# A change to a kernel

A Trainium2 kernel in Tile for eight cores. Each change is traced through the code before it is run; then its result is given, and at the end why.

## The inputs

From the reference program:

~~~python
kernel_name = 'mk_xattn_ffn_d1_seqx_r4_84614f'
~~~

The reference program's inputs, by name, type and shape, before any split over the cores:

~~~text
x: bfloat16 [8, 512, 512]
ctx_512: bfloat16 [8, 64, 128]
L0_xattn_Wq: bfloat16 [512, 512]
L0_xattn_Wkv_expand: bfloat16 [1024, 128]
L0_xattn_Wout: bfloat16 [512, 512]
L0_ffn_router_w: bfloat16 [8, 512]
L0_ffn_wg: bfloat16 [8, 512, 256]
L0_ffn_wu: bfloat16 [8, 512, 256]
L0_ffn_wd: bfloat16 [8, 256, 512]
L0_ffn_sg_w: bfloat16 [512, 256]
L0_ffn_sg_b: bfloat16 [256]
L0_ffn_su_w: bfloat16 [512, 256]
L0_ffn_su_b: bfloat16 [256]
L0_ffn_sd_w: bfloat16 [256, 512]
L0_ffn_sd_b: bfloat16 [512]
~~~

## The kernel

This version passes the check below.

~~~python
import concourse.bass as bass
import concourse.tile as tile
from concourse import mybir
from concourse.libnrt import PhysicalAddress, get_dma_mask_from_physical, logical_to_physical_core_id
from concourse.masks import make_identity
BF = mybir.dt.bfloat16
F32 = mybir.dt.float32
U32 = mybir.dt.uint32
ALU = mybir.AluOpType
ACT = mybir.ActivationFunctionType
AX = mybir.AxisListType
EXPERTS = 8
NEG = -1.0e30
def input_shard_spec():
    cores = ("core_a", "core_b", "hbm")
    return {"x": (cores, None, None), "ctx_512": (cores, None, None)}
def kernel(tc, ins, outs):
    nc = tc.nc
    ins = {k: v[:] for k, v in ins.items()}
    out = outs[0][:]
    ctxs = []
    def pool(cm):
        p = cm.__enter__()
        ctxs.append(cm)
        return p
    const = pool(tc.sbuf_pool(name="const", bufs=1))
    work = pool(tc.sbuf_pool(name="work", bufs=2))
    small = pool(tc.sbuf_pool(name="small", bufs=4))
    ps = pool(tc.psum_pool(name="ps", bufs=8))
    def bank(shape, dt=F32):
        return ps.tile(shape, dt, name="bank", tag="bank")
    xt = const.tile([128, 4, 512], BF, name="xt")
    ctxT = const.tile([128, 2, 64], BF, name="ctxT")
    wkvT = const.tile([128, 1, 1024], BF, name="wkvT")
    wqT = const.tile([128, 4, 512], BF, name="wqT", tag="wqT")
    woT = const.tile([128, 4, 512], BF, name="woT")
    for c in (0, 1):
        nc.sync.dma_start(out=xt[:, c, :], in_=ins["x"][0, c * 128:(c + 1) * 128, :])
    nc.sync.dma_start_transpose(out=wqT[:], in_=ins["L0_xattn_Wq"])
    nc.sync.dma_start_transpose(out=wkvT[:], in_=ins["L0_xattn_Wkv_expand"])
    nc.sync.dma_start_transpose(out=ctxT[:, 0:1, :], in_=ins["ctx_512"][0])
    for c in (2, 3):
        nc.sync.dma_start(out=xt[:, c, :], in_=ins["x"][0, c * 128:(c + 1) * 128, :])
    nc.sync.dma_start_transpose(out=woT[:], in_=ins["L0_xattn_Wout"])
    rw_n = const.tile([8, 512], BF, name="rw_n")
    nc.sync.dma_start(out=rw_n[:], in_=ins["L0_ffn_router_w"])
    NE = EXPERTS + 1
    wgA = const.tile([128, NE, 4, 256], BF, name="wgA")
    wuA = const.tile([128, NE, 4, 256], BF, name="wuA")
    wdA = const.tile([128, NE, 2, 512], BF, name="wdA")
    wg, wu, wd = ([w[:, e] for e in range(NE)] for w in (wgA, wuA, wdA))
    sgb = const.tile([128, 2], BF, name="sgb")
    sub = const.tile([128, 2], BF, name="sub")
    sdb = const.tile([128, 512], BF, name="sdb")
    for e in [8] + list(range(8)):
        g_s = ins["L0_ffn_sg_w"] if e == 8 else ins["L0_ffn_wg"][e]
        u_s = ins["L0_ffn_su_w"] if e == 8 else ins["L0_ffn_wu"][e]
        d_s = ins["L0_ffn_sd_w"] if e == 8 else ins["L0_ffn_wd"][e]
        nc.sync.dma_start(out=wg[e][:], in_=g_s.rearrange("(c p) i -> p c i", p=128))
        nc.sync.dma_start(out=wu[e][:], in_=u_s.rearrange("(c p) i -> p c i", p=128))
        nc.sync.dma_start(out=wd[e][:], in_=d_s.rearrange("(c p) h -> p c h", p=128))
        if e == 8:
            with nc.allow_non_contiguous_dma("bias columns"):
                nc.sync.dma_start(out=sgb[:], in_=ins["L0_ffn_sg_b"].rearrange("(c p) -> p c", p=128))
                nc.sync.dma_start(out=sub[:], in_=ins["L0_ffn_su_b"].rearrange("(c p) -> p c", p=128))
            nc.sync.dma_start(out=sdb[:], in_=ins["L0_ffn_sd_b"].rearrange("(a h) -> a h", a=1).to_broadcast([128, 512]))
    E = mybir.EngineType
    ctxs.append(tc.manual_schedule(engines={E.PE, E.Activation, E.DVE, E.Pool}))
    ctxs[-1].__enter__()
    ident = const.tile([128, 128], BF, name="ident")
    make_identity(nc, ident[:])
    half = const.tile([128, 1], F32, name="half")
    nc.gpsimd.memset(half[:], -0.5)
    junk = const.tile([128, 512], BF, name="junk")
    warm = const.tile([128, 512], BF, name="warm")
    nc.vector.memset(warm[:], 0.0)
    kbd = const.tile([128, 4, 4, 64], BF, name="kbd")
    nc.vector.memset(kbd[:], 0.0)
    vbd = const.tile([128, 8, 66], BF, name="vbd")
    nc.vector.memset(vbd[:], 0.0)
    mrow = const.tile([128, 512], BF, name="mrow")
    nc.vector.memset(mrow[:], 0.0)
    mask_t = const.tile([128, 8, 64], BF, name="mask_t")
    nc.gpsimd.memset(mask_t[:], 0.0)
    nc.gpsimd.affine_select(out=mask_t[:], in_=mask_t[:], compare_op=ALU.is_ge, fill=NEG, base=0,
                            pattern=[[0, 8], [-1, 64]], channel_multiplier=1)
    sel = const.tile([128, 8, 2, 64], BF, name="sel")
    nc.gpsimd.memset(sel[:], 0.0)
    nc.gpsimd.memset(vbd[0:64, :, 64:65], 1.0)
    nc.gpsimd.memset(vbd[64:128, :, 65:66], 1.0)
    def mm(o, l, r, start=True, stop=True):
        nc.tensor.matmul(o, lhsT=l, rhs=r, start=start, stop=stop)
    wb = bank([128, 512])
    for i in range(9):
        mm(wb[:], warm[:, 0:128], warm[:])
    def ln_bn(src):
        st = small.tile([128, 6], F32, name="st")
        nc.vector.bn_stats(out=st[:], in_=src)
        return st
    def ln_stats(src, st=None, neg=None):
        st = st or ln_bn(src)
        mv = small.tile([128, 2], F32, name="mv")
        nc.vector.bn_aggr(out=mv[:], in_=st[:])
        rs = small.tile([128, 1], F32, name="rs")
        nc.vector.tensor_scalar_add(rs[:], mv[:, 1:2], 1e-5)
        if neg is not None:
            nc.gpsimd.tensor_scalar_mul(neg[:], mv[:, 0:1], -1.0)
        nc.gpsimd.tensor_tensor(out=rs[:], in0=rs[:], in1=half[:], op=ALU.pow)
        return mv, rs
    def ln_norm(src, dst, s):
        nc.vector.tensor_scalar(out=dst, in0=src, scalar1=s[0][:, 0:1], scalar2=s[1][:], op0=ALU.subtract, op1=ALU.mult)
    def ln_sum_act(src):
        sm = small.tile([128, 1], F32, name="sm")
        nc.scalar.activation(junk[:], src, ACT.Identity, accum_out=sm[:])
        nm = small.tile([128, 1], F32, name="nm")
        nc.gpsimd.tensor_scalar_mul(nm[:], sm[:], -1.0 / 512)
        return nm
    def ln_sq_act(src, nm):
        sq = small.tile([128, 1], F32, name="sq")
        nc.scalar.activation(junk[:], src, ACT.Square, bias=nm[:], accum_out=sq[:])
        nc.gpsimd.tensor_scalar(out=sq[:], in0=sq[:], scalar1=1.0 / 512, scalar2=1e-5, op0=ALU.mult, op1=ALU.add)
        nc.gpsimd.tensor_tensor(out=sq[:], in0=sq[:], in1=half[:], op=ALU.pow)
        return sq
    def ln_norm_act(src, dst, nm, rs):
        nb = small.tile([128, 1], F32, name="nb")
        nc.gpsimd.tensor_tensor(out=nb[:], in0=nm[:], in1=rs[:], op=ALU.mult)
        nc.scalar.activation(dst, src, ACT.Identity, bias=nb[:], scale=rs[:])
    def tpose(src, n=4):
        tp = bank([128, 4, 128], BF)
        for h in range(n):
            nc.tensor.transpose(tp[:, h, :], src(h), ident[:])
        return tp
    vec, act = nc.vector.tensor_copy, nc.scalar.copy
    SL, SP, NT = 56, 64, 96
    xhT = const.tile([128, 4, 512], BF, name="xhT")
    xh = [const.tile([128, 512], BF, name=f"xh{c}", tag=f"xh{c}") for c in range(4)]
    qT = const.tile([128, 4, 512], BF, name="qT", tag="qT")
    pT = const.tile([128, 8, 512], BF, name="pT", tag="pT")
    anT = const.tile([128, 4, 512], BF, name="anT")
    x1 = const.tile([128, 4, 512], F32, name="x1")
    x2 = const.tile([128, 4, 512], BF, name="x2")
    x2T = const.tile([128, 4, 512], BF, name="x2T")
    s1, s2, nmax, ans, opb, stb, shb, avb, scb, qpb, gub = ({} for _ in range(11))
    def xh_t(c, eng):
        tp = tpose(lambda h: xh[c][:, h * 128:(h + 1) * 128])
        eng(xhT[:, :, c * 128:(c + 1) * 128], tp[:])
    def xh_n(c):
        ln_norm(xt[:, c, :], xh[c][:], s1[c])
    def tk(hf):
        return slice(hf * 256, hf * 256 + 256)
    def q_part(hf, i, o):
        if o == 0:
            qpb[hf, i] = bank([128, 2, 256])
        oc = 2 * i + o
        for h in range(4):
            mm(qpb[hf, i][:, o, :], wqT[:, h, oc * 128:(oc + 1) * 128], xhT[:, h, tk(hf)], h == 0, h == 3)
    def q_out(hf, i, eng):
        eng(qT[:, 2 * i:2 * i + 2, tk(hf)], qpb.pop((hf, i))[:])
    def q_mm(hf, i, eng):
        q_part(hf, i, 0)
        q_part(hf, i, 1)
        q_out(hf, i, eng)
    def q_chunk(c, ocs, eng=None):
        if ocs[0] == 0:
            qpb[c] = bank([128, 4, 128])
        for oc in ocs:
            for h in range(4):
                mm(qpb[c][:, oc, :], wqT[:, h, oc * 128:(oc + 1) * 128], xhT[:, h, c * 128:(c + 1) * 128], h == 0, h == 3)
        if eng:
            eng(qT[:, :, c * 128:(c + 1) * 128], qpb.pop(c)[:])
    def scores(c, hf):
        if hf == 0:
            nmax[c] = small.tile([128, 16], BF, name="nmax")
        sp = bank([128, 8, 64])
        flat = sp[:].rearrange("p a b -> p (a b)")
        for o in range(2):
            oc = 2 * hf + o
            mm(flat[:, o * 256:(o + 1) * 256], qT[:, oc, c * 128:(c + 1) * 128],
               kbd[:, oc].rearrange("p a b -> p (a b)"), o == 0, (o == 1 and c > 0))
        if c == 0:
            mm(flat, ident[:], mask_t[:].rearrange("p a b -> p (a b)"), False, True)
        scb[c, hf] = sp
    def s_max(c, hf):
        sp = scb.pop((c, hf))
        nc.vector.tensor_reduce(out=nmax[c][:, 8 * hf:8 * hf + 8], in_=sp[:], axis=AX.X, op=ALU.max, negate=True)
    def nmax_t(hf, eng):
        tp = bank([16, 2, 128], BF)
        for j in range(2):
            nc.tensor.transpose(tp[:, j, :], nmax[2 * hf + j][:], ident[:])
        eng(mrow[0:16, tk(hf)], tp[:].rearrange("p a b -> p (a b)"))
    def st_main(hf, k):
        sp = stb[hf, k] = bank([128, 2, 256])
        for j in range(2):
            mm(sp[:, j, :], kbd[:, k, 2 * j:2 * j + 2, :].rearrange("p a b -> p (a b)"), qT[:, k, tk(hf)], j == 0, False)
    def st_fin(hf, k):
        sp = stb.pop((hf, k))
        for j in range(2):
            mm(sp[:, j, :], sel[:, 2 * k + j].rearrange("p a b -> p (a b)"), mrow[:, tk(hf)], False, j == 1)
        nc.scalar.activation(pT[:, 2 * k:2 * k + 2, tk(hf)], sp[:], ACT.Exp)
    def av_mm(c, hf):
        ap_ = avb[c, hf] = bank([128, 4, 66])
        for g in range(4):
            mm(ap_[:, g, :], pT[:, 4 * hf + g, c * 128:(c + 1) * 128], vbd[:, 4 * hf + g, :])
    def av_dv(c0, hf):
        rcs = [small.tile([128, 4, 2], F32, name="rc") for _ in range(2)]
        for j in range(2):
            nc.vector.reciprocal(rcs[j][:], avb[c0 + j, hf][:, :, 64:66])
        for j in range(2):
            an = small.tile([128, 4, 2, 32], BF, name="an")
            nc.vector.tensor_tensor(out=an[:], in0=avb.pop((c0 + j, hf))[:, :, 0:64].rearrange("p g (j d) -> p g j d", j=2),
                                    in1=rcs[j][:].unsqueeze(3).to_broadcast([128, 4, 2, 32]), op=ALU.mult)
            ans[c0 + j, hf] = an[:].rearrange("p g j d -> p (g j d)")
    def av(c0, hf):
        av_mm(c0, hf)
        av_mm(c0 + 1, hf)
        av_dv(c0, hf)
    def an_t(c, hf, eng):
        tp = bank([128, 2, 128], BF)
        for o in range(2):
            nc.tensor.transpose(tp[:, o, :], ans[c, hf][:, o * 128:(o + 1) * 128], ident[:])
        eng(anT[:, 2 * hf:2 * hf + 2, c * 128:(c + 1) * 128], tp[:])
    def o_mm(c):
        op_ = opb[c] = bank([128, 512])
        if c < 2:
            mm(op_[:], ident[:], xt[:, c, :], True, False)
        for o in range(4):
            mm(op_[:], anT[:, o, c * 128:(c + 1) * 128], woT[:, o, :], c >= 2 and o == 0, o == 3)
        if c >= 2:
            nc.vector.tensor_tensor(out=x1[:, c, :], in0=op_[:], in1=xt[:, c, :], op=ALU.add)
    def o_stats(c):
        s2[c] = ln_stats(opb[c][:] if c < 2 else x1[:, c, :])
    def o_norm(c):
        ln_norm(x1[:, c, :], x2[:, c, :], s2[c])
    def x1_copy(c):
        act(x1[:, c, :], opb[c][:])
    def x1_bias(c):
        nc.gpsimd.tensor_tensor(out=x1[:, c, :], in0=x1[:, c, :], in1=sdb[:], op=ALU.add)
    def x2_t(c, eng):
        tp = tpose(lambda h: x2[:, c, h * 128:(h + 1) * 128])
        eng(x2T[:, :, c * 128:(c + 1) * 128], tp[:])
    lpb, msk, comb, lgs = {}, {}, {}, {}
    def rout(hf):
        lpb[hf] = bank([128, 2, 8])
        for j in range(2):
            c = 2 * hf + j
            for h in range(4):
                mm(lpb[hf][:, j, :], x2T[:, h, c * 128:(c + 1) * 128], rwT[:, h, :], h == 0, h == 3)
    def top2(hf):
        lg = lpb[hf]
        top = small.tile([128, 2, 8], F32, name="top")
        idx = small.tile([128, 2, 8], U32, name="idx")
        for j in range(2):
            nc.vector.max(out=top[:, j, :], in_=lg[:, j, :])
        for j in range(2):
            nc.vector.max_index(out=idx[:, j, :], in_max=top[:, j, :], in_values=lg[:, j, :])
        m0 = small.tile([128, 2, 8], F32, name="m0")
        m1 = small.tile([128, 2, 8], F32, name="m1")
        msk[hf] = small.tile([128, 2, 8], BF, name="msk")
        comb[hf] = small.tile([128, 2, 8], BF, name="comb")
        i8 = iota8[:].unsqueeze(1).to_broadcast([128, 2, 8])
        nc.vector.tensor_tensor(out=m0[:], in0=i8, in1=idx[:, :, 0:1].to_broadcast([128, 2, 8]), op=ALU.is_equal)
        nc.vector.tensor_tensor(out=m1[:], in0=i8, in1=idx[:, :, 1:2].to_broadcast([128, 2, 8]), op=ALU.is_equal)
        nc.vector.tensor_tensor(out=msk[hf][:], in0=m0[:], in1=m1[:], op=ALU.add)
    posms = const.tile([128, 4, 8], BF, name="posms")
    P = [const.tile([128, SP, 8], BF, name=f"P{c}", tag=f"xh{c}") for c in range(4)]
    Wa = const.tile([128, 4, 2, 8, 32], BF, name="Wa")
    def prefix(hf):
        pp = bank([128, 24])
        mm(pp[:, 0:16], tri[:], msk[hf][:].rearrange("p c e -> p (c e)"), True, False)
        mm(pp[:, 16:24], triK[:], msk[hf][:, 1, :], False, False)
        mm(pp[:, 16:24], onesK[:], msk[hf][:, 0, :], False, True)
        nc.vector.scalar_tensor_tensor(out=posms[:, 2 * hf:2 * hf + 2, :], in0=msk[hf][:], scalar=-200.0,
                                       in1=pp[:, 0:16].rearrange("p (c e) -> p c e", c=2), op0=ALU.mult, op1=ALU.add)
        posm1 = posms[:, 2 * hf + 1, :]
        nc.vector.scalar_tensor_tensor(out=posm1, in0=pp[:, 16:24], scalar=-1024.0 * NT, in1=posm1, op0=ALU.add, op1=ALU.max)
    def onehot(c):
        nc.vector.tensor_tensor(out=P[c][:], in0=(iota_s, iota_r)[c % 2][:], in1=posms[:, c, :].unsqueeze(1).to_broadcast([128, SP, 8]),
                                op=ALU.is_equal)
    def combs(hf):
        nc.vector.tensor_tensor(out=comb[hf][:], in0=msk[hf][:], in1=lpb[hf][:], op=ALU.mult)
    def overs(hf):
        nc.vector.scalar_tensor_tensor(out=over[:, 2 * hf:2 * hf + 2, :], in0=posms[:, 2 * hf:2 * hf + 2, :],
                                       scalar=float(SL - 200), in1=msk[hf][:], op0=ALU.is_ge, op1=ALU.mult)
    def weigh(hf):
        for j in range(2):
            c = 2 * hf + j
            nc.gpsimd.tensor_tensor(out=Wa[:, c].rearrange("t w e s -> t w s e"), in0=P[c][:].rearrange("t (w s) e -> t w s e", w=2),
                                    in1=comb[hf][:, j, :].unsqueeze(1).unsqueeze(1).to_broadcast([128, 2, 32, 8]), op=ALU.mult)
    over = const.tile([128, 4, 8], BF, name="over")
    cover = const.tile([128, 8, 4], F32, name="cover")
    ones_c = const.tile([128, 1], BF, name="ones_c")
    flag = const.tile([1, 1], mybir.dt.int32, name="flag")
    def overflow_sum():
        fb = bank([1, 32])
        mm(fb[:], ones_c[:], over[:].rearrange("p c e -> p (c e)"))
        nc.vector.tensor_reduce(out=flag[:], in_=fb[:], axis=AX.X, op=ALU.max)
    def overflow_experts():
        _, (n,) = nc.values_load_multi_w_load_instructions(
            flag[0:1, 0:1], engines=(E.PE, E.Activation, E.DVE, E.Pool, E.SP), min_val=0, max_val=128, bass_reorder=False)
        with tc.If(n > 0):
            for hf in range(2):
                nc.vector.tensor_tensor(out=cover[:, :, 2 * hf:2 * hf + 2].rearrange("p e c -> p c e"),
                                        in0=over[:, 2 * hf:2 * hf + 2, :], in1=comb[hf][:], op=ALU.mult)
            hd = const.tile([128, 3, 512], BF, name="hd", tag="pT")
            gp = bank([128, 512])
            up = bank([128, 512])
            with tc.For_i(0, EXPERTS, 1) as e:
                for ic in range(2):
                    for b, w in ((gp, wgA), (up, wuA)):
                        for h in range(4):
                            mm(b[:], w[:, bass.ds(e, 1), h, ic * 128:(ic + 1) * 128].rearrange("p a i -> p (a i)"), x2T[:, h, :],
                               h == 0, h == 3)
                    nc.scalar.activation(hd[:, 2, :], gp[:], ACT.Silu)
                    nc.vector.tensor_tensor(out=hd[:, ic, :], in0=up[:], in1=hd[:, 2, :], op=ALU.mult)
                for c in range(4):
                    yb = (gp, up)[c % 2]
                    for ic in range(2):
                        mm(yb[:], hd[:, ic, c * 128:(c + 1) * 128],
                           wdA[:, bass.ds(e, 1), ic, :].rearrange("p a i -> p (a i)"), ic == 0, ic == 1)
                    nc.vector.scalar_tensor_tensor(out=x1[:, c, :], in0=yb[:],
                                                   scalar=cover[:, bass.ds(e, 1), c:c + 1].rearrange("p a c -> p (a c)"),
                                                   in1=x1[:, c, :], op0=ALU.mult, op1=ALU.add)
    sbf = const.tile([128, 4], F32, name="sbf")
    hs = const.tile([128, 2, 512], BF, name="hs")
    def sh_mm(hf, ic, parts=(0, 1)):
        if 0 in parts:
            shb[hf, ic] = bank([128, 2, 256])
        gp = shb[hf, ic]
        for b in parts:
            for h in range(4):
                mm(gp[:, b, :], (wg, wu)[b][8][:, h, ic * 128:(ic + 1) * 128], x2T[:, h, tk(hf)], h == 0, h == 3)
    def sh_act(hf, ic):
        gp = shb.pop((hf, ic))
        sg = work.tile([128, 256], BF, name="sgs")
        nc.scalar.activation(sg[:], gp[:, 0, :], ACT.Silu, bias=sbf[:, ic:ic + 1])
        nc.vector.scalar_tensor_tensor(out=hs[:, ic, tk(hf)], in0=gp[:, 1, :], scalar=sbf[:, 2 + ic:3 + ic], in1=sg[:],
                                       op0=ALU.add, op1=ALU.mult)
    XgT = [const.tile([128, 4, 8, NT], BF, name=f"XgT{h}") for h in range(2)]
    hT = [const.tile([128, 2, 8, NT], BF, name=f"hT{h}") for h in range(2)]
    WT = const.tile([128, 4, 4, 128], BF, name="WT", tag="qT")
    Y = const.tile([128, 2, 3, 2, 512], BF, name="Y")
    def dispatch(hf, eh, engs):
        es = slice(4 * eh, 4 * eh + 4)
        for h in range(4):
            bk = bank([128, 4, NT])
            for c, lo, hi in ((0, 0, SL), (1, NT - SL, SL), (1, SL, NT)):
                r0 = c * (NT - SP)
                if hi > lo:
                    mm(bk[:, :, lo:hi].rearrange("p e s -> p s e"), x2[:, 2 * hf + c, h * 128:(h + 1) * 128],
                       P[2 * hf + c][:, lo - r0:hi - r0, es], c == 0, hi == NT)
            engs[h](XgT[hf][:, h, es, :], bk[:])
    def gu_mm(hf, p, k):
        b, w = gub[hf, p, k] = bank([128, 2, 2, NT]), (wg, wu)[k]
        for j in range(2):
            for ic in range(2):
                for h in range(4):
                    mm(b[:, j, ic, :], w[2 * p + j][:, h, ic * 128:(ic + 1) * 128],
                       XgT[hf][:, h, 2 * p + j], h == 0, h == 3)
    def gu_act(hf, p):
        sg = work.tile([128, 2, 2, NT], BF, name="sg")
        nc.scalar.activation(sg[:], gub[hf, p, 0][0][:], ACT.Silu)
        nc.vector.tensor_tensor(out=hT[hf][:, :, 2 * p:2 * p + 2, :].rearrange("q i j n -> q j i n"),
                                in0=gub[hf, p, 1][0][:], in1=sg[:], op=ALU.mult)
    def gate_up(hf, p):
        gu_mm(hf, p, 0)
        gu_mm(hf, p, 1)
        gu_act(hf, p)
    def down(hf, k, q, eng, lo=0, hi=512):
        down_y(hf, k, q, eng, lo, hi, down_mm(hf, k, q, lo, hi))
    def down_y(hf, k, q, eng, lo, hi, yb):
        eng(Y[:, hf, k, q, lo:hi], yb[:])
    def down_mm(hf, k, q, lo=0, hi=512):
        yb = bank([128, hi - lo])
        for ic in range(2):
            for j in range(4):
                mm(yb[32 * j:32 * j + 32, :], hT[hf][:, ic, 4 * q + j, 32 * k:32 * k + 32], wd[4 * q + j][:, ic, lo:hi], ic == 0, ic == 1)
        return yb
    def w_t(c, eng):
        tp = bank([128, 4, 128], BF)
        for i in range(4):
            nc.tensor.transpose(tp[:, i, :], Wa[:, c, i // 2, 4 * (i % 2):4 * (i % 2) + 4, :].rearrange("t e s -> t (e s)"), ident[:])
        eng(WT[:, c], tp[:])
    pieces = [(0, 0, 512), (1, 0, 512), (2, 0, 256), (3, 0, 256), (2, 256, 512), (3, 256, 512)]
    res = [const.tile([128, hi - lo], BF, name=f"res{i}") for i, (c, lo, hi) in enumerate(pieces)]
    obs = {}
    def comb_grp(i, g, stop=False):
        c, lo, hi = pieces[i]
        mm(obs[i][:], WT[:, c, g, :], Y[:, c // 2, c % 2 + g // 2, g % 2, lo:hi], False, stop)
    def comb_a(i):
        c, lo, hi = pieces[i]
        obs[i] = bank([128, hi - lo])
        for ic in range(2):
            mm(obs[i][:], hs[:, ic, c * 128:(c + 1) * 128], wd[8][:, ic, lo:hi], ic == 0, False)
        for g in range(3):
            comb_grp(i, g)
    def comb_b(i):
        c, lo, hi = pieces[i]
        comb_grp(i, 3, True)
        nc.vector.tensor_tensor(out=res[i][:], in0=obs[i][:], in1=x1[:, c, lo:hi], op=ALU.add)
    s1[0] = ln_stats(xt[:, 0, :])
    st1 = ln_bn(xt[:, 1, :])
    xh_n(0)
    s1[1] = ln_stats(xt[:, 1, :], st1)
    nc.gpsimd.memset(sel[0:16], 1.0)
    nc.gpsimd.affine_select(out=sel[0:16], in_=sel[0:16], compare_op=ALU.is_equal, fill=0.0, base=0,
                            pattern=[[-2, 8], [-1, 2], [0, 64]], channel_multiplier=1)
    nc.gpsimd.affine_select(out=sel[64:128], in_=sel[64:128], compare_op=ALU.is_ge, fill=NEG, base=0,
                            pattern=[[0, 8], [0, 2], [-1, 64]], channel_multiplier=1)
    nc.gpsimd.tensor_copy(mrow[64:128, 0:64], ident[64:128, 64:128])
    xh_t(0, vec)
    xh_n(1)
    nc.gpsimd.tensor_copy(ctxT[:, 1, :], ctxT[:, 0, :])
    q_chunk(0, (0,))
    xh_t(1, vec)
    q_chunk(0, (1,))
    kp = bank([128, 4, 64])
    for c in range(4):
        mm(kp[:, c, :], wkvT[:, 0, c * 128:(c + 1) * 128], ctxT[:, 0, :])
    for j in range(4):
        nc.scalar.mul(kbd[32 * j:32 * j + 32, :, j, :], kp[32 * j:32 * j + 32, :, :], float(32 ** -0.5))
    q_chunk(0, (2, 3), vec)
    q_chunk(1, (0, 1, 2, 3), act)
    nm2 = small.tile([128, 1], F32, name="nm")
    s1[2] = ln_stats(xt[:, 2, :], neg=nm2)
    nb2 = small.tile([128, 1], F32, name="nb")
    nc.gpsimd.tensor_tensor(out=nb2[:], in0=nm2[:], in1=s1[2][1][:], op=ALU.mult)
    nm3 = ln_sum_act(xt[:, 3, :])
    nc.scalar.activation(xh[2][:], xt[:, 2, :], ACT.Identity, bias=nb2[:], scale=s1[2][1][:])
    for hf in range(2):
        scores(0, hf)
        s_max(0, hf)
    rs3 = ln_sq_act(xt[:, 3, :], nm3)
    for hf in range(2):
        scores(1, hf)
        s_max(1, hf)
    iota8 = const.tile([128, 8], F32, name="iota8")
    nc.gpsimd.iota(iota8[:], pattern=[[1, 8]], base=0, channel_multiplier=0, allow_small_or_imprecise_dtypes=True)
    tri = const.tile([128, 128], BF, name="tri")
    nc.gpsimd.memset(tri[:], 1.0)
    nc.gpsimd.affine_select(out=tri[:], in_=tri[:], compare_op=ALU.is_ge, fill=0.0, base=-1,
                            pattern=[[1, 128]], channel_multiplier=-1)
    iota_s = const.tile([128, SP, 8], BF, name="iota_s")
    nc.gpsimd.iota(iota_s[:], pattern=[[1, SP], [0, 8]], base=-200, channel_multiplier=0,
                   allow_small_or_imprecise_dtypes=True)
    nc.gpsimd.memset(iota_s[:, SL:, :], -250.0)
    iota_r = const.tile([128, SP, 8], BF, name="iota_r")
    nc.gpsimd.iota(iota_r[:], pattern=[[-1, SP], [0, 8]], base=SP - 1 - 200, channel_multiplier=0,
                   allow_small_or_imprecise_dtypes=True)
    nc.gpsimd.memset(iota_r[:, 0:SP - SL, :], -250.0)
    triK = const.tile([128, 128], BF, name="triK")
    nc.gpsimd.tensor_scalar_mul(triK[:], tri[:], 1024.0)
    onesK = const.tile([128, 128], BF, name="onesK")
    nc.gpsimd.memset(onesK[:], 1024.0)
    nc.gpsimd.memset(ones_c[:], 1.0)
    nc.gpsimd.tensor_copy(sbf[:, 0:2], sgb[:])
    nc.gpsimd.tensor_copy(sbf[:, 2:4], sub[:])
    vp = bank([128, 512])
    mm(vp[:], ctxT[:].rearrange("p a b -> p (a b)"), wkvT[:, 0, 512:1024])
    st_main(0, 0)
    st_main(0, 1)
    st_main(0, 2)
    st_main(0, 3)
    rwT = const.tile([128, 4, 8], BF, name="rwT")
    tpr = bank([128, 4, 8], BF)
    for h in range(4):
        nc.tensor.transpose(tpr[:, h, :], rw_n[:, h * 128:(h + 1) * 128], ident[0:8, 0:8])
    nmax_t(0, vec)
    xh_t(2, act)
    vv = vp[:].rearrange("p (g j d) -> p g j d", g=8, j=2)
    for j in range(2):
        vec(vbd[64 * j:64 * j + 64, :, 32 * j:32 * j + 32], vv[64 * j:64 * j + 64, :, j, :])
    nc.vector.tensor_scalar(out=xh[3][:], in0=xt[:, 3, :], scalar1=nm3[:], scalar2=rs3[:], op0=ALU.add, op1=ALU.mult)
    for k in range(3):
        st_fin(0, k)
    xh_t(3, vec)
    nc.vector.tensor_copy(rwT[:], tpr[:])
    st_fin(0, 3)
    av(0, 0)
    q_part(1, 0, 0)
    av(0, 1)
    q_part(1, 0, 1)
    q_out(1, 0, act)
    an_t(0, 0, act)
    an_t(1, 0, act)
    an_t(0, 1, vec)
    an_t(1, 1, act)
    scores(2, 0)
    scores(3, 0)
    s_max(2, 0)
    s_max(3, 0)
    o_mm(0)
    o_stats(0)
    x1_copy(0)
    o_mm(1)
    o_stats(1)
    x1_copy(1)
    q_mm(1, 1, act)
    o_norm(0)
    o_norm(1)
    st_main(1, 0)
    st_main(1, 1)
    x2_t(0, act)
    scores(2, 1)
    s_max(2, 1)
    x2_t(1, act)
    scores(3, 1)
    s_max(3, 1)
    st_main(1, 2)
    st_main(1, 3)
    rout(0)
    nmax_t(1, act)
    top2(0)
    sh_mm(0, 0, (0,))
    st_fin(1, 0)
    st_fin(1, 1)
    prefix(0)
    st_fin(1, 2)
    st_fin(1, 3)
    onehot(0)
    onehot(1)
    combs(0)
    weigh(0)
    sh_mm(0, 0, (1,))
    dispatch(0, 0, (vec, vec, act, act))
    av_mm(2, 0)
    av_mm(3, 0)
    dispatch(0, 1, (vec, act, vec, act))
    av_dv(2, 0)
    dsilu = small.tile([128, 1], F32, name="dsilu")
    nc.scalar.activation(dsilu[:], half[:], ACT.Silu)
    gu_mm(0, 0, 0)
    av_mm(2, 1)
    av_mm(3, 1)
    av_dv(2, 1)
    gu_mm(0, 0, 1)
    for hf in range(2):
        an_t(2, hf, act)
        an_t(3, hf, act)
    gu_act(0, 0)
    sh_act(0, 0)
    sh_mm(0, 1)
    o_mm(2)
    o_stats(2)
    o_mm(3)
    o_norm(2)
    o_stats(3)
    gu_mm(0, 1, 0)
    gu_mm(0, 1, 1)
    o_norm(3)
    gu_act(0, 1)
    gu_mm(0, 2, 0)
    x2_t(2, act)
    sh_act(0, 1)
    gu_mm(0, 2, 1)
    gu_act(0, 2)
    gu_mm(0, 3, 0)
    x2_t(3, act)
    gu_mm(0, 3, 1)
    rout(1)
    top2(1)
    gu_act(0, 3)
    overs(0)
    sh_mm(1, 0)
    prefix(1)
    onehot(2)
    onehot(3)
    combs(1)
    overs(1)
    x1_bias(0)
    x1_bias(1)
    weigh(1)
    x1_bias(2)
    x1_bias(3)
    sh_mm(1, 1)
    w_t(0, act)
    sh_act(1, 0)
    sh_act(1, 1)
    dispatch(1, 0, (act, vec, act, vec))
    overflow_sum()
    down(0, 0, 0, act)
    down(0, 1, 0, vec)
    down(0, 2, 0, act)
    down(0, 0, 1, vec)
    dispatch(1, 1, (act, vec, act, vec))
    w_t(1, vec)
    y11 = down_mm(0, 1, 1)
    y21 = down_mm(0, 2, 1)
    overflow_experts()
    down_y(0, 1, 1, act, 0, 512, y11)
    down_y(0, 2, 1, vec, 0, 512, y21)
    gate_up(1, 0)
    comb_a(0)
    comb_b(0)
    comb_a(1)
    comb_b(1)
    gate_up(1, 1)
    w_t(2, act)
    gate_up(1, 2)
    w_t(3, vec)
    gate_up(1, 3)
    for k in range(3):
        down(1, k, 0, (act, vec, act)[k], 0, 256)
    down(1, 0, 1, vec, 0, 256)
    down(1, 1, 1, act, 0, 256)
    comb_a(2)
    comb_b(2)
    down(1, 2, 1, act, 0, 256)
    comb_a(3)
    comb_b(3)
    for k in range(2):
        down(1, k, 0, act, 256, 512)
        down(1, k, 1, vec, 256, 512)
    comb_a(4)
    comb_b(4)
    down(1, 2, 0, act, 256, 512)
    down(1, 2, 1, vec, 256, 512)
    comb_a(5)
    comb_b(5)
    recv = [const.tile([128, 7, hi - lo], BF, name=f"recv{i}") for i, (c, lo, hi) in enumerate(pieces)]
    NP = len(pieces)
    with tc.collective(replica_groups=[list(range(8))], shared_outs=[r[:] for r in recv], sems=NP + 1) as cc:
        for arm in tc.SwitchCoreId([mybir.EngineType.Pool, mybir.EngineType.SP], n=128):
            rank = arm.logical % 8
            root = arm.logical - rank
            dst = logical_to_physical_core_id(root, arm.node_id_4)
            if rank == 0:
                cc.wait_entry_barrier(synchronizes=[recv[0][:]])
                total = 0
                for r in range(1, 8):
                    src = logical_to_physical_core_id(root + r, arm.node_id_4)
                    total += get_dma_mask_from_physical(src, int(arm) % 128).bit_count()
                for i, (c, lo, hi) in enumerate(pieces):
                    nc.sync.dma_start(out=out[0, c * 128:(c + 1) * 128, lo:hi], in_=res[i][:])
                    cc.wait_inc(cc.sems[i], total, acquire=[recv[i][:]])
                    nc.sync.dma_start(out=out[1:8, c * 128:(c + 1) * 128, lo:hi].rearrange("r p h -> p r h"), in_=recv[i][:])
            else:
                pa = PhysicalAddress.from_phys(dst, node_id=arm.node_id_4)
                mask = get_dma_mask_from_physical(int(arm) % 128, dst)
                for i in range(NP):
                    cc.remote_dma(recv[i][:, rank - 1, :], res[i][:], remote_sem=cc.sems[i], local_sem=cc.sems[NP], pid=pa.pnc,
                                  routing_id=pa.rid, dma_engine_mask=mask)
                cc.wait_inc(cc.sems[NP], NP * mask.bit_count(), acquire_for_writing=[r[:] for r in res], block_collective=True)
    for cm in reversed(ctxs):
        cm.__exit__(None, None, None)
~~~

## The check

Each version is built for the chip and then run in the instruction-level simulator with its race detector on. The run must end, and the outputs must be finite and agree with the reference within bounds. A version can fail by a data race, a semaphore race, a deadlock, NaN or inf, wrong values, a read of memory that it has not written, or a refusal by the build. The simulator fills memory that was never written with NaN and refuses most reads of bytes that still belong to an earlier tile. Tile gives a tile its slot at its first write; tiles of one tag take their slots in the order in which the code first writes them, while other ready work may be reordered; a deadlock over slots is found when the kernel is built.

## Change 1, to the kernel above

~~~diff
--- before.py
+++ after.py
@@ -489,13 +489,14 @@
     s_max(2, 0)
     s_max(3, 0)
     o_mm(0)
-    o_stats(0)
+    nm0 = small.tile([128, 1], F32, name="nm")
+    s2[0] = ln_stats(opb[0][:], neg=nm0)
     x1_copy(0)
     o_mm(1)
     o_stats(1)
     x1_copy(1)
+    ln_norm_act(opb[0][:], x2[:, 0, :], nm0, s2[0][1])
     q_mm(1, 1, act)
-    o_norm(0)
     o_norm(1)
     st_main(1, 0)
     st_main(1, 1)
~~~

### Trace

1. The diff has three pieces.
   - `o_stats(0)` becomes `nm0 = small.tile(..., name="nm")` plus `s2[0] = ln_stats(opb[0][:], neg=nm0)`. This touches small tags `nm`, `st`, `mv`, `rs` and the PSUM bank of `opb[0]`.
   - After `x1_copy(1)` comes `ln_norm_act(opb[0][:], x2[:, 0, :], nm0, s2[0][1])`. It touches tag `nb`, the same bank, and `x2` chunk 0, on Pool and ScalarE.
   - `o_norm(0)` goes; it was the VectorE write of `x2[:, 0, :]`.

2. Does the first piece compute the same statistics? `o_stats(0)` evaluates `opb[c][:] if c < 2`, so it already ran `ln_stats(opb[0][:])`. The only addition is `nc.gpsimd.tensor_scalar_mul(neg[:], mv[:, 0:1], -1.0)`. `mv` is an SBUF tile, so Pool touches no PSUM, and `bn_aggr` writes `mv` before that read. `nm0` is therefore written as -mean.

3. Is the formula right? `ln_norm_act` forms `nb = nm*rs` = -mean·rs, then `Identity(rs*src + nb)` = (src - mean)·rs. The removed line had `op0=ALU.subtract, op1=ALU.mult` on `x1[:, 0, :]`, which `x1_copy(0)` fills from `opb[0]` in F32. The source values are identical. The residual is included, because `o_mm(0)` opens with `mm(op_[:], ident[:], xt[:, c, :], True, False)`.

4. Can rounding matter? One fused multiply-add replaces subtract then multiply, both in fp32, before a bf16 store. Only an occasional last-bit bf16 flip can follow. That could move a top-2 choice only at a near tie, so a small risk remains. Chunk 2's first norm, into `xh[2]`, already uses this form.

5. Operands: ScalarE reads PSUM F32 `[128, 512]`, one bank, and writes bf16 to SBUF. Bias and scale are `[128,1]` F32 SBUF pointers, which the Trainium skill's ScalarE page allows. Pool's `nb` op reads `nm0` and `rs`, both in SBUF, each core on its own partitions. Legal.

6. Tags: `nm` with 4 slots holds `nm2`, `nm3`, and now `nm0` as third. `nb` holds `nb2`, then this one as second. Neither tag wraps, and both existed already, so there is no new space. `rs` order: `s1[0]`, `s1[1]`, `s1[2]`, `s2[0]`, `s2[1]`, `s2[2]`, `s2[3]`. `s2[0]` is the fourth and its slot next comes up four later, at an eighth tile that never occurs. `mv` counts alike.

7. Does holding `opb[0]` longer lock the banks? Counting its bank as 0: `opb[1]` is 1, `q_mm(1, 1)` 2, `st_main(1, 0)` 3, `st_main(1, 1)` 4, `x2_t(0)` 5, `scores(2, 1)` 6, `x2_t(1)` 7, `scores(3, 1)` 8. Under a strict rotation of eight, the reuse is at `scores(3, 1)`. If a freed slot were handed out otherwise, the new last reader still has to be satisfiable from earlier work, which step 8 tests.

8. Is there a cycle under the per-engine order? ScalarE runs `x1_copy(0)`, `x1_copy(1)`, `ln_norm_act`, then `q_out` of `q_mm(1, 1)`. `ln_norm_act` waits on Pool's `nb`. Pool's queue ahead of that has the `neg` multiply, the `pow` of `s2[0]` and the `pow` of `s2[1]`. Those wait on VectorE `bn_aggr` and the add, which need `o_mm(0)` and `o_mm(1)`. Every one precedes `q_mm(1, 1)` on PE. Nothing there needs a later ScalarE instruction or a later bank. If PE's `q_mm` waited for bank 0, ScalarE could still finish, since its norm needs no part of `q_mm`. No cycle.

9. Could readers of the bank collide? VectorE `bn_stats`, ScalarE `x1_copy(0)` and the new ScalarE read share one bank. The skill's PSUM page names reads against reads of two engines as a collision, but Tile serializes same-bank accesses of two engines. The new read also follows `bn_stats` through mv, rs and nb, so data orders it anyway.

10. Are the readers of `x2` chunk 0 still behind its writer? `x2_t(0, act)` comes after the new write in program order, as do `dispatch(0, ...)` reads of `x2[:, 2 * hf + c, ...]`; Tile's tracking makes PE wait on ScalarE. `x1_bias(0)`, which changes `x1`, comes far later and no longer matters to the norm. No other line reads `s2[0]`.

11. Weighing: the riskiest new access is the late ScalarE read of `opb[0]`. It is closed by being written before `q_mm(1, 1)` with only earlier producers, and by the bank release following its last reader. A routing flip from rounding is the sole residue. The forecast is that the version passes.

Verdict before the run: it passes the check (chance of passing: 94 in 100).

### Result

The version passed the check.

## Why change 1 passed

A near version read memory that it had not written, or went out of bounds:

~~~text
concourse.bass_interp.WorkerFailure: Worker process crashed during simulation: 1 (exit code 1), 2 (exit code 1), 3 (exit code 1), 4 (exit code 1), 5 (exit code 1), 6 (exit code 1), 7 (exit code 1), 8 (exit code 1)
Worker 1 raised RuntimeError: Attempt to read data for sbuf tensor x1_202 (id: 35) accessed memory that's uninitialized
(The other workers' errors are in this exception's `raised`, and on stderr.)
~~~

From that version to this one:

~~~diff
--- before.py
+++ after.py
@@ -493,10 +493,10 @@
     s2[0] = ln_stats(opb[0][:], neg=nm0)
     x1_copy(0)
-    ln_norm_act(opb[0][:], x2[:, 0, :], nm0, s2[0][1])
     o_mm(1)
     o_stats(1)
+    x1_copy(1)
+    ln_norm_act(opb[0][:], x2[:, 0, :], nm0, s2[0][1])
     q_mm(1, 1, act)
     o_norm(1)
-    x1_copy(1)
     st_main(1, 0)
     st_main(1, 1)
~~~

The place most easily broken is the order of `x1_copy(1)` and `o_norm(1)`. `o_norm(1)` runs `ln_norm(x1[:, c, :], x2[:, c, :], s2[c])`, so it reads chunk 1 of `x1`. For chunks below 2 the only first writer of that chunk is `x1_copy`, `act(x1[:, c, :], opb[c][:])`; `o_mm` writes `x1` only when `c >= 2`.

The near version put `x1_copy(1)` after `o_norm(1)`. The read was then first in program order, and Tile's dependencies follow the code's order, so nothing made the VectorE read wait for the later ScalarE write. The simulator's message names the tensor, "sbuf tensor x1_202 ... uninitialized", though not the instruction; `o_norm(1)` is the only read of `x1` that the move puts ahead of its writer.

Here `x1_copy(1)` stands before `o_norm(1)`, which closes that. Chunk 0 no longer depends on `x1` for its norm: `ln_norm_act(opb[0][:], x2[:, 0, :], nm0, s2[0][1])` reads the PSUM bank that `o_mm(0)` filled, with `nm0` and `s2[0]` written before it. The rule, that a tile must be written before it is read in program order, comes from the stated check and the message.

On a chip. No chip run of this version is shown, and a pass in the simulator leaves that open.

The trace in hindsight. Steps 3 and 11 decide it: the formula matches and only earlier producers feed the new read. Step 6's count holds: `s1[3]` is never made, so `s2[0]` is the fourth of seven `rs` tiles and an eighth never occurs. The trace never tested `x1_copy(1)` against `o_norm(1)`, the order the near version broke; in this diff neither line moves relative to the other. The pass shows that on the check's inputs no routing flip of the kind in step 4 took the outputs out of bounds, and it settles step 7's question about slots.

To carry over. When a norm or copy is moved between engines, list for each chunk the first writer of every buffer still read, here `x1`, and confirm that its line precedes the reader's.
